# A run-time fallback that folds edges one by one into the self rows before each attention aggregation, for edge lists the windowed path cannot handle

A Trainium2 kernel in raw Bass, reviewed for correctness before it was run.

## The reference

~~~python
import numpy as np
import jax
import jax.numpy as jnp
def _softmax(x, axis=-1):
    return jax.nn.softmax(x, axis=axis)
def _gelu(x):
    return jax.nn.gelu(x, approximate=True)
def _silu(x):
    return jax.nn.silu(x)
def _sigmoid(x):
    return jax.nn.sigmoid(x)
def _layernorm(x, axis=-1, eps=1e-05):
    m = jnp.mean(x, axis=axis, keepdims=True)
    v = jnp.var(x, axis=axis, keepdims=True)
    return (x - m) / jnp.sqrt(v + eps)
def _scatter_add(tgt, idx, src, axis=0):
    return tgt.at[idx].add(src)
def _segment_sum(src, seg, n):
    return jax.ops.segment_sum(src, seg, n)
kernel_name = 'mk_gnn_ffn_d1_gnn_r64_79c2c3'
def setup_inputs(seed: int=0):
    np.random.seed(seed)
    _w = jnp.asarray
    def _rec_inputs():
        import jax
        import jax.numpy as jnp
        _gk = jax.random.key(seed)
        x = -8.776e-05 + 1 * jax.random.normal(jax.random.fold_in(_gk, 1), (20000, 256), jnp.float32)
        src = jax.random.randint(jax.random.fold_in(_gk, 2), (10000,), 0, 20000, jnp.int32)
        dst = jax.random.randint(jax.random.fold_in(_gk, 3), (10000,), 0, 20000, jnp.int32)
        _o = jnp.argsort(dst, stable=True)
        src = src[_o]
        dst = dst[_o]
        return (x, src, dst)
    x, src, dst = _rec_inputs()
    def _L0_gnn_setup():
        import jax, jax.numpy as jnp
        import numpy as np
        N = 20000
        E = 5000
        IN = 256
        HID = 512
        OUT = 256
        H = 4
        C1 = HID // 2 // H
        NEG_SLOPE = 0.2
        def gat_conv(x, src, dst, W, a_s, a_d, b, heads, ch):
            h = (x @ W).reshape(-1, heads, ch)
            al_s = jnp.einsum('nhc,hc->nh', h, a_s)
            al_d = jnp.einsum('nhc,hc->nh', h, a_d)
            e = jax.nn.leaky_relu(al_s[src] + al_d[dst], NEG_SLOPE)
            m = jax.ops.segment_max(e, dst, num_segments=N)
            ex = jnp.exp(e - m[dst])
            denom = jax.ops.segment_sum(ex, dst, num_segments=N)
            alpha = ex / denom[dst]
            out = jax.ops.segment_sum(alpha[:, :, None] * h[src], dst, num_segments=N)
            return out.reshape(-1, heads * ch) + b
        key = jax.random.key(seed)
        ks = jax.random.split(key, 10)
        s = 0.1
        return {'x': jax.random.normal(ks[0], (N, IN), jnp.float32), 'edge_index': jax.random.randint(ks[1], (2, E), 0, N, dtype=jnp.int64), 'W1': jax.random.normal(ks[2], (IN, H * C1), jnp.float32) * s, 'att_src1': jax.random.normal(ks[3], (H, C1), jnp.float32) * s, 'att_dst1': jax.random.normal(ks[4], (H, C1), jnp.float32) * s, 'b1': jax.random.normal(ks[5], (H * C1,), jnp.float32) * s, 'W2': jax.random.normal(ks[6], (H * C1, OUT), jnp.float32) * s, 'att_src2': jax.random.normal(ks[7], (1, OUT), jnp.float32) * s, 'att_dst2': jax.random.normal(ks[8], (1, OUT), jnp.float32) * s, 'b2': jax.random.normal(ks[9], (OUT,), jnp.float32) * s}
    _L0_gnn_all = _L0_gnn_setup()
    _L0_gnn_in = {k: v for k, v in _L0_gnn_all.items() if k in ('W1', 'att_src1', 'att_dst1', 'b1', 'W2', 'att_src2', 'att_dst2', 'b2')}
    del _L0_gnn_all
    def _L0_ffn_setup():
        import jax, jax.numpy as jnp
        import numpy as np
        BN_EPS = 0.001
        def _bn(h, g, b, m, v):
            return g * (h - m) * jax.lax.rsqrt(v + BN_EPS) + b
        key = jax.random.key(seed)
        ks = jax.random.split(key, 8)
        B, F, Df = (256, 64, 256)
        E, H, D = (8, 256, 256)
        s1 = 1.0 / np.sqrt(Df)
        s2 = 1.0 / np.sqrt(H)
        return {'x': jax.random.normal(ks[0], (B, F, Df), jnp.float32), 'Wr': jax.random.normal(ks[1], (Df, E), jnp.float32) * s1, 'br': jnp.zeros((E,), jnp.float32), 'W1': jax.random.normal(ks[2], (E, Df, H), jnp.float32) * s1, 'b1': jnp.zeros((E, H), jnp.float32), 'g1': jnp.ones((E, H), jnp.float32), 'be1': jnp.zeros((E, H), jnp.float32), 'm1': jnp.zeros((E, H), jnp.float32), 'v1': jnp.ones((E, H), jnp.float32), 'W2': jax.random.normal(ks[3], (E, H, H), jnp.float32) * s2, 'b2': jnp.zeros((E, H), jnp.float32), 'g2': jnp.ones((E, H), jnp.float32), 'be2': jnp.zeros((E, H), jnp.float32), 'm2': jnp.zeros((E, H), jnp.float32), 'v2': jnp.ones((E, H), jnp.float32), 'Wo': jax.random.normal(ks[4], (E, H, D), jnp.float32) * s2, 'bo': jnp.zeros((E, D), jnp.float32)}
    _L0_ffn_all = _L0_ffn_setup()
    _L0_ffn_in = {k: v for k, v in _L0_ffn_all.items() if k in ('Wr', 'br', 'W1', 'b1', 'g1', 'be1', 'm1', 'v1', 'W2', 'b2', 'g2', 'be2', 'm2', 'v2', 'Wo', 'bo')}
    del _L0_ffn_all
    return {'x': x, 'src': src, 'dst': dst, 'L0_gnn_W1': _L0_gnn_in['W1'], 'L0_gnn_att_src1': _L0_gnn_in['att_src1'], 'L0_gnn_att_dst1': _L0_gnn_in['att_dst1'], 'L0_gnn_b1': _L0_gnn_in['b1'], 'L0_gnn_W2': _L0_gnn_in['W2'], 'L0_gnn_att_src2': _L0_gnn_in['att_src2'], 'L0_gnn_att_dst2': _L0_gnn_in['att_dst2'], 'L0_gnn_b2': _L0_gnn_in['b2'], 'L0_ffn_Wr': _L0_ffn_in['Wr'], 'L0_ffn_br': _L0_ffn_in['br'], 'L0_ffn_W1': _L0_ffn_in['W1'], 'L0_ffn_b1': _L0_ffn_in['b1'], 'L0_ffn_g1': _L0_ffn_in['g1'], 'L0_ffn_be1': _L0_ffn_in['be1'], 'L0_ffn_m1': _L0_ffn_in['m1'], 'L0_ffn_v1': _L0_ffn_in['v1'], 'L0_ffn_W2': _L0_ffn_in['W2'], 'L0_ffn_b2': _L0_ffn_in['b2'], 'L0_ffn_g2': _L0_ffn_in['g2'], 'L0_ffn_be2': _L0_ffn_in['be2'], 'L0_ffn_m2': _L0_ffn_in['m2'], 'L0_ffn_v2': _L0_ffn_in['v2'], 'L0_ffn_Wo': _L0_ffn_in['Wo'], 'L0_ffn_bo': _L0_ffn_in['bo']}
def reference(x, src, dst, L0_gnn_W1, L0_gnn_att_src1, L0_gnn_att_dst1, L0_gnn_b1, L0_gnn_W2, L0_gnn_att_src2, L0_gnn_att_dst2, L0_gnn_b2, L0_ffn_Wr, L0_ffn_br, L0_ffn_W1, L0_ffn_b1, L0_ffn_g1, L0_ffn_be1, L0_ffn_m1, L0_ffn_v1, L0_ffn_W2, L0_ffn_b2, L0_ffn_g2, L0_ffn_be2, L0_ffn_m2, L0_ffn_v2, L0_ffn_Wo, L0_ffn_bo):
    import jax
    import jax.numpy as jnp
    def _L0_gnn_ref(x, edge_index, W1, att_src1, att_dst1, b1, W2, att_src2, att_dst2, b2):
        import jax, jax.numpy as jnp
        import numpy as np
        N = 20000
        E = 5000
        IN = 256
        HID = 512
        OUT = 256
        H = 4
        C1 = HID // 2 // H
        NEG_SLOPE = 0.2
        def gat_conv(x, src, dst, W, a_s, a_d, b, heads, ch):
            h = (x @ W).reshape(-1, heads, ch)
            al_s = jnp.einsum('nhc,hc->nh', h, a_s)
            al_d = jnp.einsum('nhc,hc->nh', h, a_d)
            e = jax.nn.leaky_relu(al_s[src] + al_d[dst], NEG_SLOPE)
            m = jax.ops.segment_max(e, dst, num_segments=N)
            ex = jnp.exp(e - m[dst])
            denom = jax.ops.segment_sum(ex, dst, num_segments=N)
            alpha = ex / denom[dst]
            out = jax.ops.segment_sum(alpha[:, :, None] * h[src], dst, num_segments=N)
            return out.reshape(-1, heads * ch) + b
        loop = jnp.arange(N, dtype=edge_index.dtype)
        src = jnp.concatenate([edge_index[0], loop])
        dst = jnp.concatenate([edge_index[1], loop])
        h1 = jax.nn.relu(gat_conv(x, src, dst, W1, att_src1, att_dst1, b1, H, C1))
        return gat_conv(h1, src, dst, W2, att_src2, att_dst2, b2, 1, OUT)
    def _L0_ffn_ref(x, Wr, br, W1, b1, g1, be1, m1, v1, W2, b2, g2, be2, m2, v2, Wo, bo):
        import jax, jax.numpy as jnp
        import numpy as np
        BN_EPS = 0.001
        def _bn(h, g, b, m, v):
            return g * (h - m) * jax.lax.rsqrt(v + BN_EPS) + b
        feat = jnp.mean(x, axis=0)
        w = jax.nn.softmax(feat @ Wr + br, axis=-1)
        h = jnp.einsum('bfd,edh->bfeh', x, W1) + b1
        h = jax.nn.relu(_bn(h, g1, be1, m1, v1))
        h = jnp.einsum('bfeh,ehk->bfek', h, W2) + b2
        h = jax.nn.relu(_bn(h, g2, be2, m2, v2))
        y = jnp.einsum('bfeh,ehd->bfed', h, Wo) + bo
        return jnp.einsum('bfed,fe->bfd', y, w)
    edge_index = jnp.stack([src, dst])
    x = x + _L0_gnn_ref(_layernorm(x, axis=-1), edge_index, L0_gnn_W1, L0_gnn_att_src1, L0_gnn_att_dst1, L0_gnn_b1, L0_gnn_W2, L0_gnn_att_src2, L0_gnn_att_dst2, L0_gnn_b2)
    x = x + _L0_ffn_ref(_layernorm(x, axis=-1)[None], L0_ffn_Wr, L0_ffn_br, L0_ffn_W1, L0_ffn_b1, L0_ffn_g1, L0_ffn_be1, L0_ffn_m1, L0_ffn_v1, L0_ffn_W2, L0_ffn_b2, L0_ffn_g2, L0_ffn_be2, L0_ffn_m2, L0_ffn_v2, L0_ffn_Wo, L0_ffn_bo)[0]
    return x
_drawn_inputs = setup_inputs
def setup_inputs(seed=0):
    import zlib
    import numpy as np
    out = dict(_drawn_inputs(seed))
    spreads = {'L0_ffn_br': (0.0, 0.497),
     'L0_ffn_b1': (0.0, 0.63),
     'L0_ffn_g1': (1.0, 0.6),
     'L0_ffn_be1': (0.0, 0.648),
     'L0_ffn_m1': (0.0, 0.644),
     'L0_ffn_v1': (1.0, 0.6),
     'L0_ffn_b2': (0.0, 0.446),
     'L0_ffn_g2': (1.0, 0.589),
     'L0_ffn_be2': (0.0, 0.471),
     'L0_ffn_m2': (0.0, 0.454),
     'L0_ffn_v2': (1.0, 0.6),
     'L0_ffn_bo': (0.0, 0.328)}
    factors = {}
    for name, (base, spread) in spreads.items():
        noise = np.random.default_rng([zlib.crc32(name.encode()), seed]).standard_normal(out[name].shape)
        drawn = base * np.exp(spread * noise) if base else spread * noise
        out[name] = jnp.asarray(drawn.astype(out[name].dtype))
    for name, factor in factors.items():
        out[name] = (out[name] * factor).astype(out[name].dtype)
    return out
~~~

## The kernel before

This version passed the check below.

Parts that the change does not touch are left out, as marked.

~~~python
import numpy as np
import concourse.bass as bass
from concourse import mybir
from contextlib import ExitStack
F32 = mybir.dt.float32
F32R = mybir.dt.float32r
BF16 = mybir.dt.bfloat16
I32 = mybir.dt.int32
ALU = mybir.AluOpType
ACT = mybir.ActivationFunctionType
AX = mybir.AxisListType
P = 128
LN_EPS = 1e-5
BN_EPS = 1e-3
SLOPE = 0.2
BIG = 3e38
NOWHERE = 1 << 20
TILE = 128
GROUP = 8
SUPER = 4
def ring(eng, count, front, back):
    front(0, 0, 0)
# ... lines 23 to 25 left out
    turns = (count - 1) // 2
    with eng.Fori(1, turns) as k:
        front(2 * k + 1, 1, k)
        back(2 * k, 0, k)
        front(2 * k + 2, 0, k + 1)
        back(2 * k + 1, 1, k)
    for i in range(2 * turns, count):
        if i + 1 < count:
            front(i + 1, (i + 1) % 2, (i + 1) // 2)
        back(i, i % 2, i // 2)
def wait_count(eng, sem, count):
    if isinstance(count, int) and count <= 0:
        return
    eng.wait_ge(sem, count)
def hold(eng, sem, count, passed):
    eng.wait_ge(sem, count)
    eng.sem_inc(passed, 1)
def stores_later(store, count):
    def back(i, b, k):
        if isinstance(i, int) and i == 0:
            return
        store(i - 1, 1 - b, k - 1 + b)
        if isinstance(i, int) and i == count - 1:
            store(i, b, k)
    return back
class Chain:
    def __init__(self, eng, sem, per_round):
        self.eng, self.sem, self.per_round, self.n, self.base = eng, sem, per_round, 0, 0
    def round(self, i):
        self.base, self.n = i * self.per_round, 0
    def link(self, ins):
        self.n += 1
        ins.then_inc(self.sem, 1)
        self.eng.wait_ge(self.sem, self.base + self.n)
    def close(self):
        assert self.n == self.per_round, (self.n, self.per_round)
def gnn_ffn(nc, x, src, dst, W1, as1, ad1, b1, W2, as2, ad2, b2, Wr, br,
            fW1, fb1, g1, be1, m1, v1, fW2, fb2, g2, be2, m2, v2, Wo, bo, out):
    N, D = x.shape
    E = src.shape[0]
    HEADS, CH = as1.shape
    HID = HEADS * CH
    NE, _, FH = fW1.shape
    KD = D // P
    KH = FH // P
    SROWS = P * SUPER
    NSUPER = -(-N // SROWS)
    TAIL = N - (NSUPER - 1) * SROWS
    NT = NSUPER * SROWS // TILE
    NG = NT // GROUP
    NPAD = NT * TILE
    EROWS = 125
    ECOLS = E // EROWS
    assert EROWS * ECOLS == E and NT % GROUP == 0 and TAIL % SUPER == 0 and TAIL <= P
    W1COLS = HID + 2 * HEADS
    W2COLS = D + 2
    top = ExitStack()
    def dram(name, shape, dt=F32):
        return nc.dram_tensor(name, shape, dt, kind="Internal").ap()
    edge_list = dram("edge_list", [E + TILE, 2], I32)
    h1_table = dram("h1_table", [NPAD, W1COLS])
    own1_table = dram("own1_table", [NPAD, W1COLS])
    h2_table = dram("h2_table", [NPAD, W2COLS])
    own2_table = dram("own2_table", [NPAD, W2COLS])
    x2_table = dram("x2_table", [NPAD, D])
    def sem(name, ctx=top):
        return ctx.enter_context(nc.semaphore(name))
    def sb(ctx, name, shape, dt=F32):
        return ctx.enter_context(nc.sbuf_tensor(name, shape, dt))
    def ps(ctx, name, shape, dt=F32):
        return ctx.enter_context(nc.psum_tensor(name, shape, dt))
    with top:
        ident = sb(top, "ident", [P, P])
        iota_row = sb(top, "iota_row", [P, TILE])
        tile_base = sb(top, "tile_base", [P, NT])
        eps_half = sb(top, "eps_half", [P, 16])
        windows = sb(top, "windows", [P, NT, 2], I32)
        place = sb(top, "place", [P, NT])
        starts = sb(top, "starts", [P, NT + 1])
        starts_i = sb(top, "starts_i", [1, NT], I32)
        bad = sb(top, "bad", [P, 1])
        bad_i = sb(top, "bad_i", [1, 1], I32)
        W1x = sb(top, "W1x", [P, KD, W1COLS])
        W2x = sb(top, "W2x", [P, HID // P, W2COLS])
        b1_col = sb(top, "b1_col", [P, HID // P])
        b2_row = sb(top, "b2_row", [P, D])
        wh = {n: sb(top, f"{n}_hi", [P, NE, KD, FH], F32R) for n in ("fW1", "fW2", "Wo")}
        wl = {n: sb(top, f"{n}_lo", [P, NE, KD, FH], F32R) for n in ("fW1", "fW2", "Wo")}
        scale = [sb(top, f"bn_scale{n}", [P, NE, KH]) for n in (1, 2)]
        shift = [sb(top, f"bn_shift{n}", [P, NE, KH]) for n in (1, 2)]
        Wr_hi = sb(top, "Wr_hi", [P, KD, NE], F32R)
        Wr_lo = sb(top, "Wr_lo", [P, KD, NE], F32R)
        br_row = sb(top, "br_row", [P, NE])
        bo_sb = sb(top, "bo_sb", [NE, D])
        phase_edges_and_layer1(locals())
        phase_aggregate(locals(), 1)
        phase_aggregate(locals(), 2)
        phase_experts(locals())
def row_view(table, i, rows=P * SUPER, per=SUPER):
    return table[bass.ds(i * P * SUPER, rows), :].rearrange("(p j) d -> p j d", j=per)
def phase_edges_and_layer1(v):
    nc, sem, sb, ps = v["nc"], v["sem"], v["sb"], v["ps"]
    N, D, E, HEADS, CH, HID, NE, FH = (v[n] for n in ("N", "D", "E", "HEADS", "CH", "HID", "NE", "FH"))
    KD, KH, NSUPER, TAIL, NT, EROWS, ECOLS, NPAD = (v[n] for n in ("KD", "KH", "NSUPER", "TAIL", "NT", "EROWS", "ECOLS", "NPAD"))
    W1COLS, W2COLS = v["W1COLS"], v["W2COLS"]
    ident, iota_row, tile_base, windows = v["ident"], v["iota_row"], v["tile_base"], v["windows"]
    starts, starts_i, bad, bad_i = v["starts"], v["starts_i"], v["bad"], v["bad_i"]
    W1x, W2x, eps_half = v["W1x"], v["W2x"], v["eps_half"]
    edge_list, x = v["edge_list"], v["x"]
    wh, wl, scale, shift = v["wh"], v["wl"], v["scale"], v["shift"]
    HCOLS = W1COLS
    with ExitStack() as ctx:
        S = lambda name: sem("a_" + name, ctx)
        xin = [sb(ctx, f"xin{b}", [P, SUPER, D]) for b in range(2)]
        z = [sb(ctx, f"z{b}", [P, SUPER, D]) for b in range(2)]
        zT = [sb(ctx, f"zT{b}", [P, KD, SUPER * P]) for b in range(2)]
        hrow = [sb(ctx, f"hrow{b}", [P, SUPER, HCOLS]) for b in range(2)]
        stats = sb(ctx, "stats", [P, SUPER, 6])
        mv = [sb(ctx, f"mv{b}", [P, SUPER, 2]) for b in range(2)]
        vare = [sb(ctx, f"vare{b}", [P, SUPER]) for b in range(2)]
        rstd = [sb(ctx, f"rstd{b}", [P, SUPER]) for b in range(2)]
        ones_bf = sb(ctx, "ones_bf", [P, P], BF16)
        ends = sb(ctx, "ends", [EROWS, 3, ECOLS], I32)
        dstf = sb(ctx, "dstf", [EROWS, 2, ECOLS])
        pairs = sb(ctx, "pairs", [EROWS, ECOLS, 2], I32)
        pad = sb(ctx, "pad", [1, TILE, 2], I32)
        before = sb(ctx, "before", [EROWS, 4, NT], BF16)
        falls = sb(ctx, "falls", [EROWS, ECOLS])
        falls_any = sb(ctx, "falls_any", [EROWS, 1], BF16)
        sizes = sb(ctx, "sizes", [P, NT])
        over = sb(ctx, "over", [P, 2])
        KHID = HID // P
        att = sb(ctx, "att", [P, KHID, 2 * HEADS])
        att2 = sb(ctx, "att2", [P, D // P, 2])
        W1T = sb(ctx, "W1T", [P, KD, KHID, P])
        W2T = sb(ctx, "W2T", [P, KHID, D // P, P])
        stage = {n: sb(ctx, f"stage_{n}", [P, NE, KD, FH]) for n in wh}
        Wr_sb = sb(ctx, "Wr_sb", [P, KD, NE])
        bn = {n: sb(ctx, f"bn_{n}", [P, NE, KH]) for n in
              ("fb1", "g1", "be1", "m1", "v1", "fb2", "g2", "be2", "m2", "v2")}
        bnt = sb(ctx, "bnt", [P, NE, KH])
        zTp = [ps(ctx, f"zTp{b}", [P, KD, SUPER * P]) for b in range(2)]
# ... lines 168 to 180 left out
        stats_seen, var_ready, rstd_ready, z_ready, zTp_ready, zT_ready, h_ready, hrow_ready = (
            S(n) for n in ("stats_seen", "var_ready", "rstd_ready", "z_ready", "zTp_ready", "zT_ready", "h_ready", "hrow_ready"))
        stage_split, dve_chain, pool_chain = S("stage_split"), S("dve_chain"), S("pool_chain")
        moments_passed = S("moments_passed")
        last = NSUPER - 1
        block = ctx.enter_context(nc.Block())
        @block.sync
        def _(sp):
            sp.wait_ge(const_ready, 1)
# ... lines 190 to 193 left out
            sp.dma_start(ends[EROWS - 1:EROWS, 2, 0:ECOLS - 1],
                         v["dst"][1 + body:E].rearrange("(p c) -> p c", p=1)).then_inc(ends_loaded, 16)
            sp.dma_start(edge_list[E:E + TILE, :].rearrange("(o e) t -> o e t", o=1), pad[:]).then_inc(list_stored, 16)
            def load(i, b, k):
                wait_count(sp, z_ready, i - 1)
                if isinstance(i, int) and i == last:
                    src = row_view(x, i, TAIL)
                    sp.dma_start(xin[b][0:TAIL // SUPER], src).then_inc(x_loaded[b], 16)
                else:
                    sp.dma_start(xin[b][:], row_view(x, i)).then_inc(x_loaded[b], 16)
            def store(i, b, k):
                if isinstance(i, int) and i == 0:
                    sp.wait_ge(pairs_ready, 1)
                    sp.dma_start(edge_list[0:E, :].rearrange("(p c) t -> p c t", c=ECOLS), pairs[:]).then_inc(list_stored, 16)
                    sp.wait_ge(list_stored, 32)
                    sp.wait_ge(starts_ready, 1)
                for j in range(NT // NSUPER):
                    t = i * (NT // NSUPER) + j
                    first = sp.value_load(starts_i[0:1, bass.ds(t, 1)], min_val=0, max_val=E)
                    sp.dma_start(windows[:, bass.ds(t, 1), :],
                                 edge_list[bass.ds(first, TILE), :].unsqueeze(1)).then_inc(window_loaded, 16)
                sp.wait_ge(hrow_ready, (i + 1) * SUPER)
                sp.dma_start(row_view(v["h1_table"], i), hrow[b][:]).then_inc(h_stored[b], 16)
                sp.dma_start(row_view(v["own1_table"], i), hrow[b][:]).then_inc(h_stored[b], 16)
            ring(sp, NSUPER, load, stores_later(store, NSUPER))
            sp.wait_ge(window_loaded, 16 * NT)
            for b in range(2):
                sp.wait_ge(h_stored[b], 32 * (NSUPER // 2))
        @block.gpsimd
        def _(pool):
            nc.gpsimd.iota(iota_row[:], pattern=[[1, TILE]], base=0, channel_multiplier=0,
                           allow_small_or_imprecise_dtypes=True)
            nc.gpsimd.iota(tile_base[:], pattern=[[TILE, NT]], base=0, channel_multiplier=0,
                           allow_small_or_imprecise_dtypes=True)
            nc.gpsimd.memset(ends[:], NOWHERE)
# ... lines 229 to 240 left out
            for l in range(2):
                b_, g_, be_, m_, v_ = (bn[q] for q in (("fb1", "g1", "be1", "m1", "v1"), ("fb2", "g2", "be2", "m2", "v2"))[l])
                half = eps_half[:].rearrange("p (e c) -> p e c", c=KH)
                for op in (lambda: nc.gpsimd.tensor_scalar(bnt[:], v_[:], BN_EPS, None, ALU.add),
                           lambda: nc.gpsimd.tensor_tensor(bnt[:], bnt[:], half, ALU.pow),
                           lambda: nc.gpsimd.tensor_tensor(scale[l][:], g_[:], bnt[:], ALU.mult),
                           lambda: nc.gpsimd.tensor_tensor(b_[:], b_[:], m_[:], ALU.subtract),
                           lambda: nc.gpsimd.tensor_tensor(b_[:], b_[:], scale[l][:], ALU.mult),
                           lambda: nc.gpsimd.tensor_tensor(shift[l][:], be_[:], b_[:], ALU.add)):
                    op().then_inc(pool_chain, 1)
                    n += 1
                    pool.wait_ge(pool_chain, n)
            for q, name in enumerate(wh):
                pool.wait_ge(stage_loaded[name], 16 * NE)
                nc.gpsimd.tensor_copy(wh[name][:], stage[name][:]).then_inc(stage_split, 1)
                pool.wait_ge(stage_split, q + 1)
                nc.gpsimd.tensor_tensor(wl[name][:], stage[name][:], wh[name][:].bitcast(F32), ALU.subtract)
            def power(i, b, k):
                pool.wait_ge(var_ready, i + 1)
                nc.gpsimd.tensor_tensor(rstd[b][:], vare[b][:], eps_half[:, 0:SUPER], ALU.pow).then_inc(rstd_ready, 1)
            ring(pool, NSUPER, power, lambda i, b, k: None)
        @block.scalar
        def _(act):
            few = ctx.enter_context(nc.allow_non_contiguous_dma(reason='vectors of parameters, once'))
            for k in range(KD):
                act.dma_start(W1x[:, k, 0:HID], v["W1"][k * P:(k + 1) * P, :]).then_inc(params_loaded, 16)
            for k in range(KHID):
                act.dma_start(W2x[:, k, 0:D], v["W2"][k * P:(k + 1) * P, :]).then_inc(params_loaded, 16)
            act.wait_ge(att_ready, 1)
            for h in range(HEADS):
                for s, a in enumerate((v["as1"], v["ad1"])):
                    c, r = h * CH // P, h * CH % P
                    act.dma_start(att[r:r + CH, c, s * HEADS + h:s * HEADS + h + 1],
                                  a[h:h + 1, :].rearrange("o c -> c o")).then_inc(params_loaded, 16)
            for s, a in enumerate((v["as2"], v["ad2"])):
# ... lines 276 to 298 left out
            ring(act, NSUPER, evac_zT, evac_h)
        @block.vector
        def _(dve):
            setup = Chain(dve, dve_set, 0)
            nc.vector.memset(att[:], 0.0).then_inc(att_ready, 1)
            nc.vector.memset(ones_bf[:], 1.0)
            dve.wait_ge(ends_loaded, 64)
            setup.link(nc.vector.tensor_copy(dstf[:], ends[:, 1:3, :]))
            setup.link(nc.vector.tensor_tensor(falls[:], dstf[:, 0, :], dstf[:, 1, :], ALU.is_gt))
            nc.vector.tensor_reduce(falls_any[:], falls[:], axis=AX.X, op=ALU.max).then_inc(falls_ready, 1)
            dve.wait_ge(const_ready, 1)
            for c in range(ECOLS):
                if c >= 4:
                    dve.wait_ge(before_used, c - 3)
                nc.vector.tensor_scalar(before[:, c % 4, :], tile_base[0:EROWS, :], dstf[:, 0, c:c + 1], None,
                                        ALU.is_gt).then_inc(before_ready, 1)
            dve.wait_ge(counted, 1)
            nc.vector.tensor_copy(starts[:, 0:NT], cnt_p[:, 0:NT])
            setup.link(nc.vector.memset(starts[:, NT:NT + 1], float(E)))
            nc.vector.tensor_copy(starts_i[:], starts[0:1, 0:NT])
            setup.link(nc.vector.tensor_tensor(sizes[:], starts[:, 1:NT + 1], starts[:, 0:NT], ALU.subtract))
            setup.link(nc.vector.tensor_reduce(over[:, 0:1], sizes[:], axis=AX.X, op=ALU.max))
            setup.link(nc.vector.tensor_scalar(over[:, 1:2], over[:, 0:1], float(TILE) + 0.5, None, ALU.is_gt))
            setup.link(nc.vector.tensor_tensor(bad[:], cnt_p[:, NT:NT + 1], over[:, 1:2], ALU.add))
            setup.link(nc.vector.tensor_scalar(bad[:], bad[:], 0.5, None, ALU.is_gt))
            nc.vector.tensor_copy(bad_i[:], bad[0:1, :]).then_inc(starts_ready, 1)
            for n, wt in enumerate((W1T, W2T)):
                dve.wait_ge(pe_set, n + 1)
                nc.vector.tensor_copy(wt[:].rearrange("p a b c -> p (a b c)"), set_p[:]).then_inc(att_ready, 1)
            dve.wait_ge(pe_set, 3)
            nc.vector.tensor_copy(W1x[:, :, HID:W1COLS], set_p[:, 0:KD * 2 * HEADS].rearrange("p (k s) -> p k s", k=KD))
            nc.vector.tensor_copy(W2x[:, :, D:W2COLS], set_p[:, 64:64 + 2 * KHID].rearrange("p (k s) -> p k s", k=KHID)).then_inc(att_ready, 1)
            dve.wait_ge(wr_loaded, 16)
            setup.link(nc.vector.tensor_copy(v["Wr_hi"][:], Wr_sb[:]))
            nc.vector.tensor_tensor(v["Wr_lo"][:], Wr_sb[:], v["Wr_hi"][:].bitcast(F32), ALU.subtract)
            chain = Chain(dve, dve_chain, 2)
            def moments(i, b, k):
                chain.round(i)
                dve.wait_ge(x_loaded[b], 16 * k + 16)
                for j in range(SUPER):
                    ins = nc.vector.bn_stats(stats[:, j, :], xin[b][:, j, :])
                chain.link(ins)
                dve.sem_inc(moments_passed, 1)
                for j in range(SUPER):
                    ins = nc.vector.bn_aggr(mv[b][:, j, :], stats[:, j, :])
                chain.link(ins)
                chain.close()
                nc.vector.tensor_scalar(vare[b][:], mv[b][:, :, 1], LN_EPS, None, ALU.add).then_inc(var_ready, 1)
            def normalise(i, b, k):
                dve.wait_ge(rstd_ready, i + 1)
                wait_count(dve, zTp_ready, i - 1)
                for j in range(SUPER):
                    ins = nc.vector.tensor_scalar(z[b][:, j, :], xin[b][:, j, :], mv[b][:, j, 0:1], rstd[b][:, j:j + 1],
                                                  ALU.subtract, ALU.mult)
                ins.then_inc(z_ready, 1)
            ring(dve, NSUPER, moments, normalise)
        @block.tensor
        def _(pe):
            for c in range(ECOLS):
                pe.wait_ge(before_ready, c + 1)
                nc.tensor.matmul(cnt_p[:, 0:NT], ones_bf[0:EROWS, :], before[:, c % 4, :], start=(c == 0),
                                 stop=(c == ECOLS - 1)).then_inc(before_used, 1)
            pe.wait_ge(falls_ready, 1)
            nc.tensor.matmul(cnt_p[:, NT:NT + 1], ones_bf[0:EROWS, :], falls_any[:], start=True, stop=True,
                             skip_group_check=True).then_inc(counted, 1)
            pe.wait_ge(params_loaded, 16 * (KD + KHID + 2 * HEADS + 2 * (D // P) + 4))
            pe.wait_ge(const_ready, 1)
            for n, (w, inner, outer) in enumerate(((W1x, KD, KHID), (W2x, KHID, D // P))):
                if n:
                    pe.wait_ge(att_ready, n + 1)
                for k in range(inner):
                    for c in range(outer):
                        q = k * outer + c
                        ins = nc.tensor.transpose(set_p[:, q * P:(q + 1) * P], w[:, k, c * P:(c + 1) * P], ident[:])
                ins.then_inc(pe_set, 1)
            pe.wait_ge(att_ready, 3)
            for k in range(KD):
                for c in range(KHID):
                    nc.tensor.matmul(set_p[:, k * 2 * HEADS:(k + 1) * 2 * HEADS], W1T[:, k, c, :], att[:, c, :],
                                     start=(c == 0), stop=(c == KHID - 1))
            for k in range(KHID):
                for c in range(D // P):
                    ins = nc.tensor.matmul(set_p[:, 64 + 2 * k:66 + 2 * k], W2T[:, k, c, :], att2[:, c, :],
                                           start=(c == 0), stop=(c == D // P - 1))
            ins.then_inc(pe_set, 1)
            pe.wait_ge(att_ready, 4)
            def transpose_z(i, b, k):
                pe.wait_ge(z_ready, i + 1)
                wait_count(pe, zT_ready, i - 1)
                for j in range(SUPER):
                    for c in range(KD):
                        ins = nc.tensor.transpose(zTp[b][:, c, j * P:(j + 1) * P], z[b][:, j, c * P:(c + 1) * P], ident[:])
                ins.then_inc(zTp_ready, 1)
            def project(i, b, k):
                pe.wait_ge(zT_ready, i + 1)
                for j in range(SUPER):
                    wait_count(pe, hrow_ready, i * SUPER + j - 1)
                    for c in range(KD):
                        ins = nc.tensor.matmul(hp[j % 2][:, 0:HCOLS], zT[b][:, c, j * P:(j + 1) * P], W1x[:, c, :],
                                               start=(c == 0), stop=(c == KD - 1))
                    ins.then_inc(h_ready, 1)
            ring(pe, NSUPER, transpose_z, project)
def phase_aggregate(v, layer):
    nc, sem, sb, ps = v["nc"], v["sem"], v["sb"], v["ps"]
    N, D, NT, NG, NSUPER, NE, KD, FH = (v[n] for n in ("N", "D", "NT", "NG", "NSUPER", "NE", "KD", "FH"))
    H = v["HEADS"] if layer == 1 else 1
    F = v["HID"] if layer == 1 else D
    COLS = v["W1COLS"] if layer == 1 else v["W2COLS"]
    C = F // H
    W2COLS = v["W2COLS"]
    table, own_table = (v["h1_table"], v["own1_table"]) if layer == 1 else (v["h2_table"], v["own2_table"])
    ident, iota_row, windows, place = v["ident"], v["iota_row"], v["windows"], v["place"]
    KF = F // P
    R = GROUP * H
    ROWS = GROUP * TILE
    UNITS = GROUP
    UNIT = 1
    OC = W2COLS if layer == 1 else D
    with ExitStack() as ctx:
        S = lambda name: sem(f"g{layer}_" + name, ctx)
        T = lambda name, shape, dt=F32: sb(ctx, f"g{layer}_" + name, shape, dt)
        gat = [T(f"gat{b}", [P, GROUP, COLS]) for b in range(2)]
        own = [T(f"own{b}", [P, GROUP, COLS]) for b in range(2)]
        sel = [T(f"sel{b}", [P, GROUP, TILE]) for b in range(2)]
        selT = T("selT", [P, GROUP, P])
        ad = T("ad", [P, GROUP, 2, H])
        sc = T("sc", [P, 2, GROUP, H])
        rep = T("rep", [P, GROUP, H])
        rows_t = T("rows_t", [R, 2, P])
        news = T("news", [R, 2 * P])
        pen = T("pen", [R, P + 1])
        run = T("run", [R, P])
        back_t = T("back_t", [R, P])
        mx = T("mx", [P, GROUP, H])
        df = T("df", [P, 2, GROUP, H])
        msg = T("msg", [P, GROUP, COLS])
        wsum = T("wsum", [P, UNITS, 2, UNIT, H])
        res = [T(f"res{b}", [P, GROUP, OC]) for b in range(2)]
        sources = [T(f"sources{b}", [P, GROUP], I32) for b in range(2)]
        bad_far = T("bad_far", [P, 1])
        if layer == 1:
            agg = T("agg", [P, GROUP, F])
            aggT = T("aggT", [P, GROUP, KF, P])
        else:
            xin = [T(f"xin{b}", [P, GROUP, D]) for b in range(2)]
            part = T("part", [P, GROUP, D])
        selp = ps(ctx, f"g{layer}_selp", [P, GROUP, P])
        adp = ps(ctx, f"g{layer}_adp", [P, 512])
        trp = ps(ctx, f"g{layer}_trp", [P, 512])
        sump = [ps(ctx, f"g{layer}_sump{q}", [P, 512]) for q in range(2)]
        if layer == 1:
            aggp = ps(ctx, "g1_aggp", [P, 512])
            outp = ps(ctx, "g1_outp", [P, 512])
# ... lines 452 to 454 left out
        place_ready, sel_ready, selp_ready, selT_ready, adp_ready = (
            S(n) for n in ("place_ready", "sel_ready", "selp_ready", "selT_ready", "adp_ready"))
        sc_ready, rows_ready, runs_ready, max_ready, df_ready, exp_ready, msg_ready = (
            S(n) for n in ("sc_ready", "rows_ready", "runs_ready", "max_ready", "df_ready", "exp_ready", "msg_ready"))
        sums_ready, agg_ready, aggp_ready, aggT_ready, outp_ready, out_taken, dve_chain = (
            S(n) for n in ("sums_ready", "agg_ready", "aggp_ready", "aggT_ready", "outp_ready", "out_taken", "dve_chain"))
        pool_chain, bad_ready = S("pool_chain"), S("bad_ready")
        runs_passed, sources_passed = S("runs_passed"), S("sources_passed")
        LINKS = 9 + UNITS * (4 if layer == 1 else 3)
        OWN_DMAS = 1 if layer == 1 else 2
        block = ctx.enter_context(nc.Block())
        def tile_rows(table, g, rows=ROWS):
            return table[bass.ds(g * ROWS, rows), :].rearrange("(j p) d -> p j d", p=P)
        @block.sync
        def _(sp):
            def load(g, b, k):
                wait_count(sp, agg_ready, (g - 1) * UNITS)
                sp.dma_start(own[b][:], tile_rows(own_table, g)).then_inc(own_loaded[b], 16)
                if layer == 2:
                    if isinstance(g, int) and g == NG - 1:
                        full = (N - g * ROWS) // P
                        rest = N - g * ROWS - full * P
                        sp.dma_start(xin[b][:, 0:full], tile_rows(v["x"], g, full * P)).then_inc(own_loaded[b], 16)
                        sp.dma_start(xin[b][0:rest, full], v["x"][N - rest:N, :]).then_inc(own_loaded[b], 16)
                    else:
                        sp.dma_start(xin[b][:], tile_rows(v["x"], g)).then_inc(own_loaded[b], 16)
            def store(g, b, k):
                if layer == 1:
                    sp.wait_ge(out_taken, (g + 1) * GROUP)
                    sp.dma_start(tile_rows(v["h2_table"], g), res[b][:]).then_inc(res_stored[b], 16)
                    sp.dma_start(tile_rows(v["own2_table"], g), res[b][:]).then_inc(res_stored[b], 16)
                else:
                    sp.wait_ge(agg_ready, (g + 1) * UNITS)
                    sp.dma_start(tile_rows(v["x2_table"], g), res[b][:]).then_inc(res_stored[b], 16)
            ring(sp, NG, load, store)
            for b in range(2):
                sp.wait_ge(res_stored[b], (32 if layer == 1 else 16) * (NG // 2))
        @block.gpsimd
        def _(pool):
            nc.gpsimd.memset(news[:], 1.0).then_inc(place_ready, 1)
            def gather(g, b, k):
                wait_count(pool, msg_ready, g - 1)
                nc.gpsimd.tensor_copy(sources[b][:], windows[:, bass.ds(g * GROUP, GROUP), 0]).then_inc(pool_chain, 1)
                hold(pool, pool_chain, g + 1, sources_passed)
                for j in range(GROUP):
                    pool.indirect_dma_start(gat[b][:, j, :], None, table,
                                            bass.IndirectOffsetOnAxis(ap=sources[b][:, j:j + 1], axis=0)).then_inc(gathered[b], 16)
            ring(pool, NG, gather, lambda g, b, k: None)
        @block.scalar
        def _(act):
            def evac_sel(g, b, k):
# ... lines 506 to 510 left out
            def exponent(g, b, k):
                act.wait_ge(df_ready, g + 1)
                wait_count(act, sums_ready, g * UNITS)
                nc.scalar.activation(msg[:, :, F:F + 2 * H].rearrange("p j (s h) -> p s j h", s=2), df[:], ACT.Exp).then_inc(exp_ready, 1)
                if layer == 1:
                    for u in range(UNITS):
                        act.wait_ge(aggp_ready, g * UNITS + u + 1)
# ... lines 518 to 525 left out
            ring(act, NG, evac_sel, exponent)
        @block.vector
        def _(dve):
            nc.vector.tensor_scalar(bad_far[:], v["bad"][:], float(NOWHERE), None, ALU.mult).then_inc(bad_ready, 1)
            dve.wait_ge(bad_ready, 1)
            nc.vector.scalar_tensor_tensor(out=place[:], in0=windows[:, :, 1], scalar=bad_far[:, 0:1], in1=v["tile_base"][:],
                                           op0=ALU.add, op1=ALU.subtract).then_inc(place_ready, 1)
            dve.wait_ge(place_ready, 2)
            def select(g, b, k):
                wait_count(dve, sums_ready, (g - 1) * UNITS)
                here = place[:, bass.ds(g * GROUP, GROUP)].unsqueeze(2).broadcast_to([P, GROUP, TILE])
                nc.vector.tensor_tensor(sel[b][:], here, iota_row[:].unsqueeze(1).broadcast_to([P, GROUP, TILE]),
                                        ALU.is_equal).then_inc(sel_ready, 1)
            chain = Chain(dve, dve_chain, LINKS)
            def attend(g, b, k):
                chain.round(g)
# ... lines 542 to 547 left out
                chain.link(nc.vector.tensor_tensor(sc[:, 1], ad[:, :, 0, :], ad[:, :, 1, :], ALU.add))
                nc.vector.scalar_tensor_tensor(out=sc[:], in0=sc[:], scalar=SLOPE, in1=sc[:], op0=ALU.mult, op1=ALU.max).then_inc(sc_ready, 1)
                dve.wait_ge(rows_ready, g + 1)
                chain.link(nc.vector.tensor_copy(rows_t[:], trp[0:R, 0:2 * P].rearrange("r (s e) -> r s e", s=2)))
                chain.link(nc.vector.tensor_tensor(news[:, 1:P], rows_t[:, 1, 1:P], rows_t[:, 1, 0:P - 1], ALU.not_equal))
                chain.link(nc.vector.tensor_scalar(pen[:], news[:, 0:P + 1], -BIG, None, ALU.mult))
                chain.link(nc.vector.tensor_tensor_scan(run[:], pen[:, 0:P], rows_t[:, 0, :], -BIG, ALU.add, ALU.max))
                nc.vector.tensor_tensor_scan(back_t[:, ::-1], pen[:, 1:P + 1][:, ::-1], run[:, ::-1], -BIG, ALU.add, ALU.max).then_inc(runs_ready, 1)
                dve.wait_ge(max_ready, g + 1)
                chain.link(nc.vector.tensor_tensor(mx[:], trp[:, 256:256 + R].rearrange("p (j h) -> p j h", j=GROUP), sc[:, 1], ALU.max))
                chain.link(nc.vector.tensor_tensor(df[:], sc[:], mx[:].unsqueeze(1).broadcast_to([P, 2, GROUP, H]), ALU.subtract))
                nc.vector.tensor_scalar(df[:], df[:], 0.0, None, ALU.min).then_inc(df_ready, 1)
                dve.wait_ge(exp_ready, g + 1)
                chain.link(nc.vector.scalar_tensor_tensor(
                    out=msg[:, :, F + H:F + 2 * H], in0=msg[:, :, F + H:F + 2 * H], scalar=-1.0,
                    in1=trp[:, 256 + R:256 + 2 * R].rearrange("p (j h) -> p j h", j=GROUP), op0=ALU.add, op1=ALU.mult))
                nc.vector.tensor_tensor(
                    msg[:, :, 0:F].rearrange("p j (h c) -> p j h c", h=H), gat[b][:, :, 0:F].rearrange("p j (h c) -> p j h c", h=H),
                    msg[:, :, F:F + H].unsqueeze(3).broadcast_to([P, GROUP, H, C]), ALU.mult).then_inc(msg_ready, 1)
                if layer == 2:
                    nc.vector.tensor_tensor(xin[b][:], xin[b][:], v["b2_row"][:].unsqueeze(1).broadcast_to([P, GROUP, D]), ALU.add)
                    if not (isinstance(g, int) and g < 2):
                        dve.wait_ge(res_stored[b], 16 * k)
                for u in range(UNITS):
# ... lines 572 to 577 left out
                    if layer == 1:
# ... lines 579 to 584 left out
                        nc.vector.tensor_tensor(heads(a), heads(a), w[:, 1].unsqueeze(3).broadcast_to([P, UNIT, H, C]),
                                                ALU.mult).then_inc(agg_ready, 1)
                    else:
                        nc.vector.reciprocal(w[:, 1], w[:, 1])
                        chain.link(nc.vector.scalar_tensor_tensor(out=part[:, u, :], in0=mine[:, 0, 0:F], scalar=w[:, 0, 0, 0:1],
                                                                  in1=total[:, 0, 0:F], op0=ALU.mult, op1=ALU.add))
                        nc.vector.scalar_tensor_tensor(out=res[b][:, u, :], in0=part[:, u, :], scalar=w[:, 1, 0, 0:1],
                                                       in1=xin[b][:, u, :], op0=ALU.mult, op1=ALU.add).then_inc(agg_ready, 1)
                chain.close()
            ring(dve, NG, select, attend)
# ... lines 595 to 639 left out
def phase_experts(v):
    nc, sem, sb, ps = v["nc"], v["sem"], v["sb"], v["ps"]
    D, NE, FH, KD, KH, NSUPER, TAIL = (v[n] for n in ("D", "NE", "FH", "KD", "KH", "NSUPER", "TAIL"))
    ident, wh, wl, scale, shift = v["ident"], v["wh"], v["wl"], v["scale"], v["shift"]
    last = NSUPER - 1
    with ExitStack() as ctx:
        S = lambda name: sem("e_" + name, ctx)
        T = lambda name, shape, dt=F32: sb(ctx, "e_" + name, shape, dt)
# ... lines 648 to 679 left out
        HALVES = 2
# ... lines 681 to 727 left out
        def _(act):
            def ahead(i, b, k, n):
# ... lines 730 to 735 left out
                if n == 5:
                    act.wait_ge(exp_in, i + 1)
                    nc.scalar.activation(share[b][:], logit[:], ACT.Exp).then_inc(exp_ready, 1)
            def relu(l, i, e, last_w):
                for c in range(KH):
# ... lines 741 to 754 left out
        def _(dve):
            chain = Chain(dve, dve_chain, 5)
            def ahead(i, b, k, n):
                w = width(i)
                if n == 0:
# ... lines 760 to 767 left out
                    chain.link(ins)
                    nc.vector.tensor_scalar(vare[:], mv[:, :, 1], LN_EPS, None, ALU.add).then_inc(var_ready, 1)
                if n == 1:
                    dve.wait_ge(rstd_ready, i + 1)
# ... lines 772 to 781 left out
                if n == 4:
# ... lines 783 to 786 left out
                    nc.vector.tensor_tensor(logit[:, 0:w], logit[:, 0:w], top1[:, 0:w].unsqueeze(2).broadcast_to([P, w, NE]),
                                            ALU.subtract).then_inc(exp_in, 1)
                if n == 5:
                    dve.wait_ge(exp_ready, i + 1)
                    chain.link(nc.vector.tensor_reduce(tot[:, 0:w], share[b][:, 0:w], axis=AX.X, op=ALU.add))
                    nc.vector.reciprocal(tot[:, 0:w], tot[:, 0:w]).then_inc(tot_ready, 1)
                    dve.wait_ge(tot_ready, i + 1)
                    nc.vector.tensor_tensor(share[b][:, 0:w], share[b][:, 0:w], tot[:, 0:w].unsqueeze(2).broadcast_to([P, w, NE]),
                                            ALU.mult).then_inc(share_ready, 1)
                    chain.close()
                if n == 6:
                    dve.wait_ge(shareT_p, i + 1)
                    nc.vector.tensor_copy(shareT[:, 0:w * P], misc[0:NE, 1, 0:w * P]).then_inc(shareT_ready, 1)
                if n == 7:
# ... lines 801 to 803 left out
                    both = misc[:].rearrange("p q (j d) -> p (q j) d", d=D)
                    nc.vector.tensor_tensor(acc[b][:, 0:w], both[:, 0:w], xin[b][:, 0:w], ALU.add).then_inc(acc_ready, 1)
            def low(l, i, e, w):
                for c in range(KH):
                    dve.wait_ge(hi_ready[l], (i * NE + e) * KH + c + 1)
                    nc.vector.tensor_tensor(h_lo[l][:, c, 0:w], h[l][:, c, 0:w], h_hi[l][:, c, 0:w].bitcast(F32),
                                            ALU.subtract).then_inc(lo_ready[l], 1)
            def step(i, b, k, e):
                w = width(i)
# ... lines 813 to 896 left out
_INS = ["x", "src", "dst", "L0_gnn_W1", "L0_gnn_att_src1", "L0_gnn_att_dst1", "L0_gnn_b1", "L0_gnn_W2", "L0_gnn_att_src2",
# ... lines 898 to 900 left out
def kernel(**inputs):
# ... lines 902 to 907 left out
    for name in _INS:
        a = _np.ascontiguousarray(inputs[name])
        arrays[f"in_{name}"] = a
        args.append(nc.dram_tensor(f"in_{name}", a.shape, _mybir.dt.from_np(a.dtype), kind="ExternalInput").ap())
    shape = inputs["x"].shape
    args.append(nc.dram_tensor("out_0", shape, _mybir.dt.float32, kind="ExternalOutput").ap())
# ... lines 914 to 917 left out
~~~

## The change

The windowed aggregation needs destinations in sorted order and at most 128 edges per tile of 128 nodes; otherwise `bad` is set and every edge is moved out of its window. The new `phase_edge_by_edge` runs before each aggregation and tests `bad_i` at run time. When it is set, the phase walks the E edges in order with an online softmax, keeping a running maximum and denominator per node in `softmax_state` and updating the destination's row of `own1_table` or `own2_table`. The aggregation that follows then sees only the self term, which already holds the full sum.

~~~diff
--- before.py
+++ after.py
@@ -87,8 +87,9 @@
     own1_table = dram("own1_table", [NPAD, W1COLS])
     h2_table = dram("h2_table", [NPAD, W2COLS])
     own2_table = dram("own2_table", [NPAD, W2COLS])
     x2_table = dram("x2_table", [NPAD, D])
+    softmax_state = dram("softmax_state", [NPAD, 2 * HEADS])
     def sem(name, ctx=top):
         return ctx.enter_context(nc.semaphore(name))
     def sb(ctx, name, shape, dt=F32):
         return ctx.enter_context(nc.sbuf_tensor(name, shape, dt))
@@ -117,9 +118,11 @@
         Wr_lo = sb(top, "Wr_lo", [P, KD, NE], F32R)
         br_row = sb(top, "br_row", [P, NE])
         bo_sb = sb(top, "bo_sb", [NE, D])
         phase_edges_and_layer1(locals())
+        phase_edge_by_edge(locals(), 1)
         phase_aggregate(locals(), 1)
+        phase_edge_by_edge(locals(), 2)
         phase_aggregate(locals(), 2)
         phase_experts(locals())
 def row_view(table, i, rows=P * SUPER, per=SUPER):
     return table[bass.ds(i * P * SUPER, rows), :].rearrange("(p j) d -> p j d", j=per)
@@ -397,8 +400,100 @@
                         ins = nc.tensor.matmul(hp[j % 2][:, 0:HCOLS], zT[b][:, c, j * P:(j + 1) * P], W1x[:, c, :],
                                                start=(c == 0), stop=(c == KD - 1))
                     ins.then_inc(h_ready, 1)
             ring(pe, NSUPER, transpose_z, project)
+def phase_edge_by_edge(v, layer):
+    nc, sem, sb = v["nc"], v["sem"], v["sb"]
+    E, NT = v["E"], v["NT"]
+    H = v["HEADS"] if layer == 1 else 1
+    F = v["HID"] if layer == 1 else v["D"]
+    COLS = v["W1COLS"] if layer == 1 else v["W2COLS"]
+    C = F // H
+    table, own_table = (v["h1_table"], v["own1_table"]) if layer == 1 else (v["h2_table"], v["own2_table"])
+    state, edge_list, bad_i = v["softmax_state"], v["edge_list"], v["bad_i"]
+    with ExitStack() as ctx:
+        S = lambda name: sem(f"s{layer}_" + name, ctx)
+        T = lambda name, shape, dt=F32: sb(ctx, f"s{layer}_" + name, shape, dt)
+        edges = T("edges", [1, E, 2], I32)
+        parts = T("parts", [P, 2, H])
+        first = T("first", [P, 2, H])
+        src_row = T("src_row", [1, COLS])
+        row = T("row", [1, COLS])
+        st = T("st", [1, 2, H])
+        score = T("score", [1, H])
+        top = T("top", [1, H])
+        df = T("df", [1, 2, H])
+        ex = T("ex", [1, 2, H])
+        inv = T("inv", [1, H])
+        w = T("w", [1, 2, H])
+        add = T("add", [1, F])
+        edges_loaded, parts_loaded, first_ready, state_stored = (
+            S(n) for n in ("edges_loaded", "parts_loaded", "first_ready", "state_stored"))
+        rows_loaded, rows_stored, df_ready, ex_ready, row_ready, dve_chain, dve_edge, passed = (
+            S(n) for n in ("rows_loaded", "rows_stored", "df_ready", "ex_ready", "row_ready", "dve_chain", "dve_edge", "passed"))
+        block = ctx.enter_context(nc.Block())
+        @block.sync
+        def _(sp):
+            with sp.If(sp.value_load(bad_i[0:1, 0:1], min_val=0, max_val=1) > 0):
+                sp.dma_start(edges[:], edge_list[0:E, :].unsqueeze(0)).then_inc(edges_loaded, 16)
+                with sp.Fori(0, NT) as t:
+                    sp.dma_start(parts[:], own_table[bass.ds(t * P, P), F:F + 2 * H].rearrange("p (s h) -> p s h", s=2)).then_inc(parts_loaded, 16)
+                    sp.wait_ge(first_ready, t + 1)
+                    sp.dma_start(state[bass.ds(t * P, P), 0:2 * H].rearrange("p (s h) -> p s h", s=2), first[:]).then_inc(state_stored, 16)
+                    sp.wait_ge(state_stored, 16 * t + 16)
+                    sp.sem_inc(passed, 1)
+                sp.wait_ge(edges_loaded, 16)
+                with sp.Fori(0, E) as e:
+                    s = sp.value_load(edges[0:1, bass.ds(e, 1), 0], min_val=0, max_val=v["N"] - 1)
+                    d = sp.value_load(edges[0:1, bass.ds(e, 1), 1], min_val=0, max_val=v["N"] - 1)
+                    sp.dma_start(src_row[:], table[bass.ds(s, 1), :]).then_inc(rows_loaded, 16)
+                    sp.dma_start(row[:], own_table[bass.ds(d, 1), :]).then_inc(rows_loaded, 16)
+                    sp.dma_start(st[:], state[bass.ds(d, 1), 0:2 * H].rearrange("p (s h) -> p s h", s=2)).then_inc(rows_loaded, 16)
+                    sp.wait_ge(row_ready, e + 1)
+                    sp.dma_start(own_table[bass.ds(d, 1), :], row[:]).then_inc(rows_stored, 16)
+                    sp.dma_start(state[bass.ds(d, 1), 0:2 * H].rearrange("p (s h) -> p s h", s=2), st[:]).then_inc(rows_stored, 16)
+                    sp.wait_ge(rows_stored, 32 * e + 32)
+                    sp.sem_inc(passed, 1)
+        @block.scalar
+        def _(act):
+            with act.If(act.value_load(bad_i[0:1, 0:1], min_val=0, max_val=1) > 0):
+                with act.Fori(0, E) as e:
+                    act.wait_ge(df_ready, e + 1)
+                    nc.scalar.activation(ex[:], df[:], ACT.Exp).then_inc(ex_ready, 1)
+        @block.vector
+        def _(dve):
+            with dve.If(dve.value_load(bad_i[0:1, 0:1], min_val=0, max_val=1) > 0):
+                init = Chain(dve, dve_chain, 1)
+                with dve.Fori(0, NT) as t:
+                    init.round(t)
+                    dve.wait_ge(parts_loaded, 16 * t + 16)
+                    init.link(nc.vector.tensor_tensor(first[:, 0], parts[:, 0], parts[:, 1], ALU.add))
+                    nc.vector.scalar_tensor_tensor(out=first[:, 0], in0=first[:, 0], scalar=SLOPE, in1=first[:, 0],
+                                                   op0=ALU.mult, op1=ALU.max)
+                    nc.vector.memset(first[:, 1], 1.0).then_inc(first_ready, 1)
+                chain = Chain(dve, dve_edge, 9)
+                with dve.Fori(0, E) as e:
+                    chain.round(e)
+                    heads = lambda t: t[:, 0:F].rearrange("p (h c) -> p h c", h=H)
+                    wide = lambda t: t.unsqueeze(2).broadcast_to([1, H, C])
+                    dve.wait_ge(rows_loaded, 48 * e + 48)
+                    chain.link(nc.vector.tensor_tensor(score[:], src_row[:, F:F + H], row[:, F + H:F + 2 * H], ALU.add))
+                    chain.link(nc.vector.scalar_tensor_tensor(out=score[:], in0=score[:], scalar=SLOPE, in1=score[:],
+                                                              op0=ALU.mult, op1=ALU.max))
+                    chain.link(nc.vector.tensor_tensor(top[:], st[:, 0], score[:], ALU.max))
+                    nc.vector.tensor_tensor(df[:, 0], st[:, 0], top[:], ALU.subtract)
+                    nc.vector.tensor_tensor(df[:, 1], score[:], top[:], ALU.subtract).then_inc(df_ready, 1)
+                    dve.wait_ge(ex_ready, e + 1)
+                    chain.link(nc.vector.tensor_tensor(w[:, 0], st[:, 1], ex[:, 0], ALU.mult))
+                    chain.link(nc.vector.tensor_tensor(st[:, 1], w[:, 0], ex[:, 1], ALU.add))
+                    chain.link(nc.vector.tensor_scalar(st[:, 0], top[:], 1.0, None, ALU.mult))
+                    chain.link(nc.vector.reciprocal(inv[:], st[:, 1]))
+                    nc.vector.tensor_tensor(w[:, 0], w[:, 0], inv[:], ALU.mult)
+                    chain.link(nc.vector.tensor_tensor(w[:, 1], ex[:, 1], inv[:], ALU.mult))
+                    nc.vector.tensor_tensor(heads(add), heads(src_row), wide(w[:, 1]), ALU.mult)
+                    chain.link(nc.vector.tensor_tensor(heads(row), heads(row), wide(w[:, 0]), ALU.mult))
+                    nc.vector.tensor_tensor(row[:, 0:F], row[:, 0:F], add[:], ALU.add).then_inc(row_ready, 1)
+                    chain.close()
 def phase_aggregate(v, layer):
     nc, sem, sb, ps = v["nc"], v["sem"], v["sb"], v["ps"]
     N, D, NT, NG, NSUPER, NE, KD, FH = (v[n] for n in ("N", "D", "NT", "NG", "NSUPER", "NE", "KD", "FH"))
     H = v["HEADS"] if layer == 1 else 1
~~~

## The check

The check is the build for the chip, then a run in the instruction-level simulator with its race detector on. The run must end, and the outputs must be finite and agree with the reference within bounds. The ways it can end:

A. it passes
B. a data race: two accesses to the same memory (SBUF, PSUM or DRAM) that nothing orders, a PSUM bank conflict among them
C. a semaphore race: a wait that different increments can meet, or an increment or clear that is not ordered with a wait and can change what the wait sees
D. deadlock or hang: instructions wait on each other for ever, whether the build finds the cycle, the simulator stops, or the run times out
E. NaN or inf turns up in an output or on the way
F. wrong values: finite, but they differ from the reference by more than the check allows
G. a read of memory that was never written or still holds another tile's data, or an access out of bounds
H. the build refuses the kernel: no space, an operand or instruction that the hardware rules do not allow, or a check of the builder such as low-precision accumulation
I. the chip stops the program with an error

## The review, before the run

**Which path runs.** All new work sits under `If(... value_load(bad_i ...) > 0)` on three engines. `setup_inputs` sorts by `dst`, so `falls` is zero. With 10000 edges over 20000 nodes, a 128-node tile averages 64 edges with a spread near 8, far below the 128.5 limit. So `bad_i` is 0 and all three branches are skipped. The earlier version agrees: with `bad` set, `bad_far` would have discarded every edge, yet it passed.

**What does execute.** Per layer this is three `value_load`s of `bad_i`, three untaken branches and the block's entry and exit. `bad_i` is written once, by `nc.vector.tensor_copy(bad_i[:], bad[0:1, :]).then_inc(starts_ready, 1)`. Sync waits on `starts_ready` in that phase, so the write precedes the block boundary for scalar and vector too. The vector engine also waits on later instructions of its own, such as the `Wr_hi` link. Nothing rewrites `bad_i`. All three engines read the same value, so no engine enters a branch alone.

**Space.** The top-level tensors take about 109.9 KB per partition, 98,304 bytes of it in the six split weight tensors. `edges` as `[1, E, 2]` I32 costs 80,000 bytes, and the other new tiles about 3.4 KB. The total is near 193 KB. The Trainium skill's SBUF page gives about 208 KiB usable, so it fits. No PSUM is used. The 12 semaphores per call are scoped to the phase.

**Legality of the body, which the build still sees.**
- The largest `own_table` slice ends at 159·128+128 = 20480 = NPAD. `s` and `d` are at most 19999, and `e` stays below E.
- `edges` moves 80,000 contiguous bytes on one partition. The skill's DMA page allows 65,535 descriptors per engine; even one descriptor per 8-byte pair gives only 10000 in all.
- For layer 2, H=1 and `"p (s h) -> p s h"` yields `[P, 2, 1]` with unit steps, so no strided last dimension appears.
- `assert self.n == self.per_round` holds: three score links, then `w0`, `st1`, `st0`, `inv`, `w1` and `row` make 9.
- Dynamic slices, symbolic wait counts and `value_load` on sync already appear in the passing kernel. `If`, and `value_load` on scalar and vector, are new in the code shown.

**The skipped body, traced anyway.**
- Initial loop: `parts` is reloaded only after `first_ready` reaches t+1. `first` is rewritten only after sync has waited for `state_stored` at 16t+16 and issued the next load.
- Edge loop: three loads give 48 per trip, matching `48 * e + 48`. Two stores give 32, matching `32 * e + 32`. Sync waits for both stores before the next loads, so a repeated destination reads its updated row and state.
- `ex` is overwritten only after the next `df_ready`, which follows this trip's reads on vector.
- Same-engine dependences: `w[:, 0]` completes behind the linked `w[:, 1]`, and `add` completes behind the linked `row` product.

**Numerics.** The state starts at the leaky self score with denominator 1. Each edge forms `w0 = den·exp(old−top)` and `ex1 = exp(score−top)`, and the row becomes `(row·w0 + src·ex1)/den'`. That is the online softmax. Sources come from the unmodified `table`, and the attention columns of `row` are left alone. With `bad` clear, the own tables are unchanged, so the outputs are those of the earlier version.

**Uninitialised reads.** `softmax_state` and the new tiles are touched only inside the skipped branch.

**Least trust.** The control-flow build deserves it: `If` around `Fori` on scalar and vector, and register-valued waits reaching 480,000 on `rows_loaded`. No shown line or page limits those, and no trip executes them. A builder check on them, or on the layer-2 `[P, 2, 1]` transfers, is the remaining way to fail.

Chances: A 0.82, B 0.03, C 0.03, D 0.03, E 0.005, F 0.01, G 0.015, H 0.055, I 0.005.

Forecast: A

## The result

The version passed the check.

## Which parts matter

Each of these was run through the same check:

- the change without its part at lines 121 to 122 (from `phase_aggregate(locals(), 1)`) of the kernel before: passed the check

## Why

**What the check exercised.** On these inputs the new bodies should be skipped. `dst` is sorted in `setup_inputs`, so `falls` stays zero. A 128-node tile holds about 64 edges on average with a spread near 8, and `float(TILE) + 0.5` is about eight spreads above that.

The passing earlier kernel points the same way. With `bad` set, the multiplication by `float(NOWHERE)` would have moved `place` out of every window and dropped all edge terms.

The run without the part at the two call sites also passed. The fallback is therefore not needed for right values here. No run printed the value of `bad_i`, so the skip is a firm inference and not a reading.

**The flag.** The only writer shown is `nc.vector.tensor_copy(bad_i[:], bad[0:1, :]).then_inc(starts_ready, 1)`. Sync waits for `starts_ready` in the same block, and the new phase opens its own block afterwards. Sync, scalar and vector each test the same word with the same `> 0`, so they agree on the branch.

If one engine lacked the test, it would enter its loop alone. For scalar, that means waiting at `act.wait_ge(df_ready, e + 1)` for an increment that never comes (not run).

**Space.** The shown top-level tensors take 109,892 bytes per partition, `edges` takes 80,000, and the other new tiles take 3,376. The total of 193,268 is below the roughly 208 KiB (212,992 bytes) that the review cites.

The margin depends on `T` entering the tiles in the phase's own `ExitStack`. The stage tensors, `xin`, `z`, `zT` and `hrow` of the first phase alone take 82,176 bytes. With `edges` in `top` beside them, the sum passes 270,000 and does not fit (not run).

**Code built but not executed.** `assert self.n == self.per_round` runs while the kernel is built, even for a branch never taken at run time. The edge body has nine calls to `chain.link`, matching `Chain(dve, dve_edge, 9)`. Eight or ten would stop the build. The build also accepted `If` around `Fori` on three engines, the symbolic waits and the layer-2 one-head access patterns.

**The body by reading (not run).** Each trip loads three rows and waits for `48 * e + 48`. It stores two rows and waits for `32 * e + 32` before the next trip's loads, so a repeated destination reads its own update. Waiting for only one store would let the next load read a stale row or state. Swapping `w[:, 0]` and `w[:, 1]` would exchange the old sum's weight with the new edge's, giving finite wrong values.

**Not settled.** Neither passing run is evidence that the fallback computes the right sum, that its loops end, or that they are free of races. A list that sets `bad_i` would be needed for that.

## On a chip

The simulator pass leaves the fallback untried on a chip as well, since these inputs should not enter it; this rests on the code. Its vector steps depend on the links in `Chain`, because the Trainium skill's page "VectorE: DVE Perf Modes" states that back-to-back vector instructions without a wait can read stale results. Nothing shown measures the cost of the extra `value_load`s and branches.

## The review in hindsight

The review was right, and the deciding step was asking which path runs: "`bad_i` is 0 and all three branches are skipped." It supported this with the sort in `setup_inputs`, the load per tile, and the earlier kernel's pass, in which a set `bad` would have lost every edge. That reduced the question to what the build sees plus three flag reads, and the review then worked through space with real byte counts and counted the nine links.

It named the control-flow build as the place of least trust, and the pass shows the builder accepted it. The review also traced the skipped body and found its counts consistent. That tracing is sound by reading, but the pass does not confirm it.

## What to carry to other kernels

When a change adds work under a run-time condition, first work out from the inputs whether the condition holds. If it does not, a pass covers the build, the space and the test of the flag, and says nothing of how the body runs or what it computes. Still check what is evaluated at build time, such as tile space and Python assertions on link counts, because an untaken branch does not hide those. Before trusting the fallback itself, run it on an input that sets the flag.
